# Group-norm statistics moved one batch earlier, tap-matrix building split between two engines, and the start-up clear of the image buffers narrowed

A Trainium2 kernel in raw Bass, reviewed for correctness before it was run.

## The reference

~~~python
import numpy as np
import jax
import jax.numpy as jnp
def _softmax(x, axis=-1):
    return jax.nn.softmax(x, axis=axis)
def _gelu(x):
    return jax.nn.gelu(x, approximate=True)
def _silu(x):
    return jax.nn.silu(x)
def _sigmoid(x):
    return jax.nn.sigmoid(x)
def _layernorm(x, axis=-1, eps=1e-05):
    m = jnp.mean(x, axis=axis, keepdims=True)
    v = jnp.var(x, axis=axis, keepdims=True)
    return (x - m) / jnp.sqrt(v + eps)
def _scatter_add(tgt, idx, src, axis=0):
    return tgt.at[idx].add(src)
def _segment_sum(src, seg, n):
    return jax.ops.segment_sum(src, seg, n)
kernel_name = 'mk_conv_preact_d1_conv_nchw64_r2_b7154a'
def setup_inputs(seed: int=0):
    np.random.seed(seed)
    _w = jnp.asarray
    def _rec_inputs():
        import jax
        import jax.numpy as jnp
        _gk = jax.random.key(seed)
        x = -7.109e-05 + 0.9999 * jax.random.normal(jax.random.fold_in(_gk, 1), (16, 32, 128, 128), jnp.float32)
        return x
    x = _rec_inputs()
    def _L0_conv_setup():
        import jax, jax.numpy as jnp
        from jax import lax
        import numpy as np
        B, C, H, W = (16, 32, 128, 128)
        K = 3
        PAD = (K - 1) // 2
        key = jax.random.key(seed)
        ks = jax.random.split(key, 5)
        x = jax.random.normal(ks[0], (B, C, H, W), dtype=jnp.float32)
        w1 = jax.random.normal(ks[1], (C * K * K, C), dtype=jnp.float32) * 0.1
        b1 = jax.random.normal(ks[2], (C * K * K,), dtype=jnp.float32) * 0.1
        fscale = jax.random.normal(ks[3], (C,), dtype=jnp.float32) * 0.1
        conv_bias = jax.random.normal(ks[4], (C,), dtype=jnp.float32) * 0.1
        return {'x': x, 'w1': w1, 'b1': b1, 'fscale': fscale, 'conv_bias': conv_bias}
    _L0_conv_all = _L0_conv_setup()
    _L0_conv_in = {k: v for k, v in _L0_conv_all.items() if k in ('w1', 'b1', 'fscale', 'conv_bias')}
    del _L0_conv_all
    return {'x': x, 'L0_conv_w1': _L0_conv_in['w1'], 'L0_conv_b1': _L0_conv_in['b1'], 'L0_conv_fscale': _L0_conv_in['fscale'], 'L0_conv_conv_bias': _L0_conv_in['conv_bias']}
def reference(x, L0_conv_w1, L0_conv_b1, L0_conv_fscale, L0_conv_conv_bias):
    import jax
    import jax.numpy as jnp
    def _L0_conv_ref(x, w1, b1, fscale, conv_bias):
        import jax, jax.numpy as jnp
        from jax import lax
        import numpy as np
        B, C, H, W = (16, 32, 128, 128)
        K = 3
        PAD = (K - 1) // 2
        b, c, h, w = x.shape
        avg = x.mean(axis=(2, 3))
        dyn = avg @ w1.T + b1
        wk = jax.nn.sigmoid(dyn).reshape(b * c, 1, K, K)
        xf = x.reshape(1, b * c, h, w)
        y = lax.conv_general_dilated(xf, wk, window_strides=(1, 1), padding=[(PAD, PAD), (PAD, PAD)], feature_group_count=b * c, dimension_numbers=('NCHW', 'OIHW', 'NCHW'))
        y = y.reshape(b, c, h, w) + conv_bias[None, :, None, None]
        fs = fscale[None, :, None, None]
        return (x - y) * fs * x + y
    def _gn(v, G=32, eps=1e-05):
        B_, C_, H_, W_ = v.shape
        g = v.reshape(B_, G, C_ // G, H_, W_)
        m = jnp.mean(g, axis=(2, 3, 4), keepdims=True)
        s = jnp.var(g, axis=(2, 3, 4), keepdims=True)
        return ((g - m) / jnp.sqrt(s + eps)).reshape(v.shape)
    def _ln_c(v, eps=1e-06):
        m = jnp.mean(v, axis=1, keepdims=True)
        s = jnp.var(v, axis=1, keepdims=True)
        return (v - m) / jnp.sqrt(s + eps)
    def _ln_t(v, eps=1e-05):
        m = jnp.mean(v, axis=-1, keepdims=True)
        s = jnp.var(v, axis=-1, keepdims=True)
        return (v - m) / jnp.sqrt(s + eps)
    def _to_tokens(v):
        B_, C_, H_, W_ = v.shape
        return v.reshape(B_, C_, H_ * W_).transpose(0, 2, 1)
    def _from_tokens(t, like):
        B_, C_, H_, W_ = like.shape
        return t.transpose(0, 2, 1).reshape(B_, C_, H_, W_)
    x = x + _L0_conv_ref(_gn(x), L0_conv_w1, L0_conv_b1, L0_conv_fscale, L0_conv_conv_bias)
    return x
_drawn_inputs = setup_inputs
def setup_inputs(seed=0):
    import zlib
    import numpy as np
    out = dict(_drawn_inputs(seed))
    spreads = {}
    factors = {}
    for name, (base, spread) in spreads.items():
        noise = np.random.default_rng([zlib.crc32(name.encode()), seed]).standard_normal(out[name].shape)
        drawn = base * np.exp(spread * noise) if base else spread * noise
        out[name] = jnp.asarray(drawn.astype(out[name].dtype))
    for name, factor in factors.items():
        out[name] = (out[name] * factor).astype(out[name].dtype)
    return out
~~~

## The kernel before

This version passed the check below.

~~~python
from contextlib import ExitStack
import numpy as np
import concourse.bass as bass
from concourse import mybir
F32 = mybir.dt.float32
F16 = mybir.dt.float16
ALU = mybir.AluOpType
ACT = mybir.ActivationFunctionType
AX_X = mybir.AxisListType.X
B, C, H, W = 16, 32, 128, 128
TAPS = 3
ROWS, HALO, SLOTS = 16, 2, 7
BLOCKS = H // ROWS
GROUPS = -(-C // SLOTS)
BODY = ROWS * SLOTS
PARTS = BODY + HALO * SLOTS
OUTS = BODY + SLOTS
CHANS = SLOTS * GROUPS
FULL = C - GROUPS * (SLOTS - 1)
SPAN = BLOCKS * W
HALF = SPAN // 2
PADDED = W + 2
IMAGE = H * W
EPS = 1e-5
TAP_SCALE = 64.0
VARIANTS = 2 * TAPS
TAP_COLS = -(-OUTS // TAPS) * TAPS
SETS = TAPS * TAPS
XBUFS = 4
LAPS = (B - XBUFS) // XBUFS
LOADS = SLOTS + HALO + 1
STORES = SLOTS + GROUPS + 2
_AT = {}
_N = 0
for _name, _width in (("average", PARTS), ("band", TAP_COLS), ("centre", GROUPS * SETS), ("spread", TAPS * CHANS),
                      ("phase", PARTS), ("own", SLOTS)):
    _AT[_name] = (_N, _N + _width)
    _N += _width
CONST_COLS = _N
def place():
    p = np.arange(PARTS)
    slot = np.where(p < BODY, p // ROWS, (p - BODY) % SLOTS)
    row = np.where(p < BODY, p % ROWS, ROWS + (p - BODY) // SLOTS)
    return slot, row
def constants():
    slot, row = place()
    own = slot[:, None] == np.arange(SLOTS)[None, :]
    same = slot[:, None] == slot[None, :]
    body = (np.arange(PARTS) < BODY)[:, None]
    near = np.abs(row[:, None] - row[None, :]) <= 1
    phase = (slot + row) % TAPS
    c = np.zeros((PARTS, CONST_COLS), np.float32)
    def put(name, value):
        a, b = _AT[name]
        c[:value.shape[0], a:b] = value.reshape(value.shape[0], -1)
    put("average", (same & body) / np.float32(ROWS))
    band = np.zeros((PARTS, TAP_COLS), np.float32)
    band[:, :OUTS] = (same & near)[:, :OUTS]
    put("band", band)
    centre = np.zeros((PARTS, GROUPS, TAPS, TAPS), np.float32)
    for p in range(PARTS):
        centre[p, :, 1, phase[p]] = -1.0
    put("centre", centre)
    spread = np.zeros((PARTS, TAPS, SLOTS, GROUPS), np.float32)
    spread[:, :, :, :] = (own & (row == 0)[:, None])[:, None, :, None]
    put("spread", spread)
    ph = np.zeros((TAPS * CHANS, PARTS), np.float32)
    for q in range(TAPS):
        ph[q * CHANS:(q + 1) * CHANS] = phase[None, :] == q
    put("phase", ph)
    put("own", own.astype(np.float32))
    return c
def lay_out(w1, b1, fscale, conv_bias):
    slot, row = place()
    phase = (slot + row) % TAPS
    w = np.zeros((CHANS, TAPS, TAPS, CHANS), np.float32)
    w[:C, :, :, :C] = w1.reshape(C, TAPS, TAPS, C)
    w = w.reshape(SLOTS, GROUPS, TAPS, TAPS, CHANS)
    b = np.zeros((CHANS, TAPS, TAPS), np.float32)
    b[:C] = b1.reshape(C, TAPS, TAPS)
    b = b.reshape(SLOTS, GROUPS, TAPS, TAPS)
    wr = np.zeros((TAPS, CHANS, GROUPS, TAPS, TAPS, SLOTS), np.float32)
    br = np.zeros((PARTS, GROUPS, TAPS, TAPS), np.float32)
    for q in range(TAPS):
        for ph in range(TAPS):
            tap = (ph - q + 1) % TAPS
            wr[ph, :, :, :, q, :] = w[:, :, tap].transpose(3, 1, 2, 0)
            mine = phase == ph
            br[mine, :, :, q] = b[slot[mine], :, tap, :]
    gate = np.zeros((2, CHANS), np.float32)
    gate[0, :C] = fscale
    gate[1, :C] = conv_bias
    gate = gate.reshape(2, SLOTS, GROUPS)[:, slot].transpose(1, 0, 2)
    return (wr.reshape(TAPS * CHANS, -1), br.reshape(PARTS, -1), np.ascontiguousarray(gate.reshape(PARTS, -1)))
def build(nc, x, w1r, b1r, gate, const, out):
    with ExitStack() as ctx:
        def sb(name, shape, dt=F32):
            return ctx.enter_context(nc.sbuf_tensor(name, shape, dt))
        def ps(name, shape):
            return ctx.enter_context(nc.psum_tensor(name, shape, F32))
        def sem(name):
            return ctx.enter_context(nc.semaphore(name))
        cst = sb("cst", [PARTS, CONST_COLS])
        w1s = sb("w1s", [TAPS * CHANS, GROUPS * SETS * SLOTS])
        b1s = sb("b1s", [PARTS, GROUPS * SETS])
        gates = sb("gates", [PARTS, 2, GROUPS])
        band = sb("band", [PARTS, TAP_COLS], F16)
        ones = sb("ones", [PARTS, PARTS])
        numbers = sb("numbers", [PARTS, 4, GROUPS])
        minus_half, eps, inv_scale, tap_scale = (numbers[:, k] for k in range(4))
        neg_fs = sb("neg_fs", [PARTS, GROUPS])
        bias64 = sb("bias64", [PARTS, GROUPS])
        def const_of(name, parts=PARTS):
            a, b = _AT[name]
            return cst[0:parts, a:b]
        xs = sb("xs", [PARTS, XBUFS, GROUPS, SPAN])
        z_hi = sb("z_hi", [PARTS, 2, GROUPS, BLOCKS, PADDED], F16)
        z_lo = sb("z_lo", [PARTS, 2, GROUPS, BLOCKS, PADDED], F16)
        taps = sb("taps", [PARTS, 2, GROUPS, VARIANTS, 128], F16)
        gate_t = sb("gate_t", [PARTS, 2, SPAN])
        gated = sb("gated", [PARTS, 2, SPAN])
        halves = sb("halves", [PARTS, GROUPS, 2, 6])
        row_stats = sb("row_stats", [PARTS, GROUPS, 2])
        neg_mean = sb("neg_mean", [PARTS, 2, GROUPS])
        moments = sb("moments", [PARTS, 2, GROUPS])
        square = sb("square", [PARTS, GROUPS])
        zstats = sb("zstats", [PARTS, 2, GROUPS])
        var_eps = sb("var_eps", [PARTS, GROUPS])
        rstd = sb("rstd", [PARTS, 2, GROUPS])
        rstd64 = sb("rstd64", [PARTS, GROUPS])
        gate_scale = sb("gate_scale", [PARTS, 2, GROUPS])
        gate_part = sb("gate_part", [PARTS, GROUPS])
        gate_bias = sb("gate_bias", [PARTS, 2, GROUPS])
        skip_scale = sb("skip_scale", [PARTS, 2, GROUPS])
        skip_bias = sb("skip_bias", [PARTS, 2, GROUPS])
        avg = sb("avg", [PARTS, GROUPS])
        avg_cols = sb("avg_cols", [PARTS, TAPS * CHANS])
        avg_rows = sb("avg_rows", [TAPS * CHANS, PARTS])
        own_dyn = sb("own_dyn", [PARTS, GROUPS * SETS, SLOTS])
        dyn_sum = sb("dyn_sum", [PARTS, GROUPS * SETS])
        dyn = sb("dyn", [PARTS, GROUPS * SETS])
        sig = sb("sig", [PARTS, GROUPS * SETS])
        less_one = sb("less_one", [PARTS, GROUPS * SETS])
        tap = sb("tap", [PARTS, GROUPS, SETS])
        tap_split = sb("tap_split", [PARTS, 2, GROUPS, 2, SETS], F16)
        conv_ps = ps("conv_ps", [128, 2, 2, 512])
        stat_ps = ps("stat_ps", [128, 512])
        avg_ps = ps("avg_ps", [128, 512])
        dyn_ps = ps("dyn_ps", [128, 512])
        x_loaded = [sem(f"x_loaded{i}") for i in range(XBUFS)]
        x_stored = [sem(f"x_stored{i}") for i in range(XBUFS)]
        params_loaded = sem("params_loaded")
        consts_loaded = sem("consts_loaded")
        slots_zeroed = sem("slots_zeroed")
        pads_zeroed = sem("pads_zeroed")
        ones_set = sem("ones_set")
        gate_params_set = sem("gate_params_set")
        band_set = sem("band_set")
        halves_done = sem("halves_done")
        rows_done = sem("rows_done")
        mean_done = sem("mean_done")
        neg_mean_ready = sem("neg_mean_ready")
        dev_ready = sem("dev_ready")
        square_ready = sem("square_ready")
        moments_ready = sem("moments_ready")
        zstats_done = sem("zstats_done")
        zstats_copied = sem("zstats_copied")
        var_eps_ready = sem("var_eps_ready")
        rstd_ready = sem("rstd_ready")
        avg_ready = sem("avg_ready")
        avg_cols_ready = sem("avg_cols_ready")
        gate_scale_ready = sem("gate_scale_ready")
        gate_part_ready = sem("gate_part_ready")
        affine_ready = sem("affine_ready")
        avg_rows_done = sem("avg_rows_done")
        avg_rows_ready = sem("avg_rows_ready")
        dyn_done = sem("dyn_done")
        own_dyn_ready = sem("own_dyn_ready")
        dyn_sum_ready = sem("dyn_sum_ready")
        dyn_ready = sem("dyn_ready")
        sig_ready = sem("sig_ready")
        less_one_ready = sem("less_one_ready")
        tap_ready = sem("tap_ready")
        tap_hi_ready = sem("tap_hi_ready")
        tap_split_ready = sem("tap_split_ready")
        taps_ready = sem("taps_ready")
        z_hi_ready = sem("z_hi_ready")
        z_lo_ready = sem("z_lo_ready")
        conv_done = sem("conv_done")
        gate_ready = sem("gate_ready")
        skip_ready = sem("skip_ready")
        gated_ready = sem("gated_ready")
        out_ready = sem("out_ready")
        block = ctx.enter_context(nc.Block())
        def at_least(eng, s, value):
            if not isinstance(value, int) or value > 0:
                eng.wait_ge(s, value)
        def batch(lap, v):
            return XBUFS * lap + 1 + v
        def uses(lap, v):
            return lap + (1 + v) // XBUFS + 1
        def in_batches(v_and_after, lap):
            return not isinstance(lap, int) or 0 <= XBUFS * lap + 1 + v_and_after < B
        def schedule(eng, step):
            for v in range(-XBUFS, 0):
                step(0, v)
            with eng.Fori(0, LAPS) as lap:
                for v in range(XBUFS):
                    step(lap, v)
            for v in range(B - 1 - XBUFS * LAPS):
                step(LAPS, v)
        @block.sync
        def _(sp):
            sp.dma_start(cst[:], const).then_inc(consts_loaded, 16)
            sp.dma_start(w1s[:], w1r).then_inc(params_loaded, 16)
            sp.dma_start(b1s[:], b1r).then_inc(params_loaded, 16)
            sp.dma_start(gates[:].rearrange("p a g -> p (a g)"), gate).then_inc(params_loaded, 16)
            def dram(image, row, dims, v):
                return bass.AP(v.tensor, v.offset + image * IMAGE + row * W, dims)
            def load(lap, v):
                i, buf = batch(lap, v), (1 + v) % XBUFS
                if i is not None and not (isinstance(i, int) and i < XBUFS):
                    sp.wait_ge(x_stored[buf], 16 * STORES * (uses(lap, v) - 1))
                src = x[i]
                tile = xs[:, buf, :, :].rearrange("p g (k w) -> p (g k) w", w=W)
                for c in range(SLOTS):
                    n = BLOCKS * (GROUPS if c < SLOTS - 1 else FULL)
                    sp.dma_start(tile[ROWS * c:ROWS * (c + 1), 0:n, :],
                                 dram(GROUPS * c, 0, [[W, ROWS], [ROWS * W, n], [1, W]], src)).then_inc(x_loaded[buf], 16)
                for h in range(HALO):
                    p = BODY + SLOTS * h
                    n = BLOCKS * GROUPS
                    sp.dma_start(tile[p:p + SLOTS - 1, 0:n, :],
                                 dram(0, ROWS + h, [[GROUPS * IMAGE, SLOTS - 1], [ROWS * W, n], [1, W]], src)
                                 ).then_inc(x_loaded[buf], 16)
                n = BLOCKS * FULL - 1
                sp.dma_start(tile[BODY + SLOTS - 1:PARTS:SLOTS, 0:n, :],
                             dram(GROUPS * (SLOTS - 1), ROWS, [[W, HALO], [ROWS * W, n], [1, W]], src)
                             ).then_inc(x_loaded[buf], 16)
            def store(lap, v):
                i, buf = batch(lap, v), (1 + v) % XBUFS
                sp.wait_ge(out_ready, GROUPS * i + GROUPS)
                dst = out[i]
                tile = xs[:, buf, :, :].rearrange("p g (k w) -> p (g k) w", w=W)
                for c in range(SLOTS):
                    n = BLOCKS * (GROUPS if c < SLOTS - 1 else FULL)
                    sp.dma_start(dram(GROUPS * c, 1, [[W, ROWS - 1], [ROWS * W, n], [1, W]], dst),
                                 tile[ROWS * c + 1:ROWS * (c + 1), 0:n, :]).then_inc(x_stored[buf], 16)
                for g in range(GROUPS):
                    m = SLOTS if g < FULL else SLOTS - 1
                    sp.dma_start(dram(g, ROWS, [[GROUPS * IMAGE, m], [ROWS * W, BLOCKS - 1], [1, W]], dst),
                                 tile[BODY:BODY + m, BLOCKS * g:BLOCKS * (g + 1) - 1, :]).then_inc(x_stored[buf], 16)
                top = xs[:, buf, :, 0:W]
                sp.dma_start(dram(0, 0, [[GROUPS * IMAGE, SLOTS - 1], [IMAGE, GROUPS], [1, W]], dst),
                             top[0:ROWS * (SLOTS - 1):ROWS, :, :]).then_inc(x_stored[buf], 16)
                sp.dma_start(dram(GROUPS * (SLOTS - 1), 0, [[IMAGE, 1], [IMAGE, FULL], [1, W]], dst),
                             top[ROWS * (SLOTS - 1):ROWS * (SLOTS - 1) + 1, 0:FULL, :]).then_inc(x_stored[buf], 16)
            sp.wait_ge(slots_zeroed, XBUFS)
            def step(lap, v):
                if in_batches(v + 3, lap):
                    load(lap, v + 3)
                if in_batches(v, lap):
                    store(lap, v)
            schedule(sp, step)
            for buf in range(XBUFS):
                sp.wait_ge(x_stored[buf], 16 * STORES * (B // XBUFS))
        @block.tensor
        def _(pe):
            pe.wait_ge(consts_loaded, 16)
            pe.wait_ge(params_loaded, 48)
            pe.wait_ge(ones_set, 1)
            def mean(lap, v):
                i = batch(lap, v)
                pe.wait_ge(rows_done, i + 1)
                nc.tensor.matmul(stat_ps[0:PARTS, 0:GROUPS], const_of("average"), row_stats[:, :, 0],
                                 start=True, stop=True).then_inc(mean_done, 1)
            def spread_stats(lap, v):
                i = batch(lap, v)
                pe.wait_ge(moments_ready, i + 1)
                nc.tensor.matmul(stat_ps[0:PARTS, 0:2 * GROUPS], const_of("average"),
                                 moments[:].rearrange("p a g -> p (a g)"), start=True, stop=True).then_inc(zstats_done, 1)
            def averages(lap, v):
                i = batch(lap, v)
                pe.wait_ge(avg_cols_ready, i + 1)
                nc.tensor.matmul(avg_ps[0:TAPS * CHANS, 0:PARTS], avg_cols[:], ones[:],
                                 start=True, stop=True).then_inc(avg_rows_done, 1)
            def dynamics(lap, v):
                i = batch(lap, v)
                pe.wait_ge(avg_rows_ready, i + 1)
                nc.tensor.matmul(dyn_ps[0:PARTS, 0:GROUPS * SETS * SLOTS], avg_rows[:], w1s[:],
                                 start=True, stop=True).then_inc(dyn_done, 1)
            def conv(lap, v, g):
                i, par = batch(lap, v), (1 + v) % 2
                n = GROUPS * i + g
                acc = conv_ps[:, (par + g) % 2]
                at_least(pe, gated_ready, n - 1)
                pe.wait_ge(taps_ready, n + 1)
                pe.wait_ge(z_hi_ready, n + 1)
                pe.wait_ge(z_lo_ready, n + 1)
                products = [(half, z, dw) for half, z in ((0, z_hi), (0, z_lo), (1, z_hi)) for dw in range(TAPS)]
                for at, (half, z, dw) in enumerate(products):
                    first, last = at == 0, at == len(products) - 1
                    for bank, off, k0, k1, parts in ((0, 0, 0, 4, PARTS), (1, 0, 4, 7, PARTS), (1, 3 * W, 7, 8, BODY)):
                        mm = nc.tensor.matmul(acc[:, bank, off:off + (k1 - k0) * W],
                                              taps[0:parts, par, g, half * TAPS + dw, :],
                                              z[0:parts, par, g, k0:k1, dw:dw + W],
                                              start=first and off == 0, stop=last, skip_group_check=True)
                mm.then_inc(conv_done, 1)
            def step(lap, v):
                now, nxt = in_batches(v, lap), in_batches(v + 1, lap)
                for s in range(GROUPS):
                    if nxt and s < 4:
                        (mean, spread_stats, averages, dynamics)[s](lap, v + 1)
                    if now:
                        conv(lap, v, s)
            schedule(pe, step)
        @block.vector
        def _(dve):
            for buf in range(XBUFS):
                nc.vector.memset(xs[:, buf], 0.0).then_inc(slots_zeroed, 1)
            dve.wait_ge(consts_loaded, 16)
            nc.vector.tensor_copy(band[:], const_of("band")).then_inc(band_set, 1)
            def bn(lap, v, g):
                i, buf = batch(lap, v), (1 + v) % XBUFS
                if g == 0:
                    dve.wait_ge(x_loaded[buf], 16 * LOADS * uses(lap, v))
                for h in range(2):
                    ins = nc.vector.bn_stats(halves[:, g, h, :], xs[:, buf, g, h * HALF:(h + 1) * HALF])
                ins.then_inc(halves_done, 1)
            def rows(lap, v):
                for g in range(GROUPS):
                    ins = nc.vector.bn_aggr(row_stats[:, g, :], halves[:, g].rearrange("p h s -> p (h s)"))
                ins.then_inc(rows_done, 1)
            def about_mean(lap, v):
                i, par = batch(lap, v), (1 + v) % 2
                dve.wait_ge(mean_done, i + 1)
                nc.vector.tensor_scalar(neg_mean[:, par], stat_ps[0:PARTS, 0:GROUPS], -1.0, None,
                                        ALU.mult).then_inc(neg_mean_ready, 1)
                dve.wait_ge(neg_mean_ready, i + 1)
                nc.vector.tensor_tensor(moments[:, 0], row_stats[:, :, 0], neg_mean[:, par],
                                        ALU.add).then_inc(dev_ready, 1)
                dve.wait_ge(dev_ready, i + 1)
                nc.vector.tensor_tensor(square[:], moments[:, 0], moments[:, 0], ALU.mult).then_inc(square_ready, 1)
                dve.wait_ge(square_ready, i + 1)
                nc.vector.tensor_tensor(moments[:, 1], row_stats[:, :, 1], square[:], ALU.add).then_inc(moments_ready, 1)
            def avg_of_phase(lap, v):
                i = batch(lap, v)
                dve.wait_ge(avg_rows_done, i + 1)
                nc.vector.tensor_tensor(avg_rows[:], avg_ps[0:TAPS * CHANS, 0:PARTS], const_of("phase", TAPS * CHANS),
                                        ALU.mult).then_inc(avg_rows_ready, 1)
            def own_taps(lap, v):
                i = batch(lap, v)
                dve.wait_ge(dyn_done, i + 1)
                nc.vector.tensor_tensor(own_dyn[:], dyn_ps[0:PARTS, 0:GROUPS * SETS * SLOTS].rearrange("p (a c) -> p a c", c=SLOTS),
                                        const_of("own").unsqueeze(1).to_broadcast([PARTS, GROUPS * SETS, SLOTS]),
                                        ALU.mult).then_inc(own_dyn_ready, 1)
                dve.wait_ge(own_dyn_ready, i + 1)
                nc.vector.tensor_reduce(dyn_sum[:], own_dyn[:], AX_X, ALU.add).then_inc(dyn_sum_ready, 1)
                dve.wait_ge(dyn_sum_ready, i + 1)
                nc.vector.tensor_tensor(dyn[:], dyn_sum[:], b1s[:], ALU.add).then_inc(dyn_ready, 1)
            def low(lap, v, g):
                i, par, buf = batch(lap, v), (1 + v) % 2, (1 + v) % XBUFS
                n = GROUPS * i + g
                at_least(dve, conv_done, n + 1 - 2 * GROUPS)
                dve.wait_ge(z_hi_ready, n + 1)
                nc.vector.scalar_tensor_tensor(
                    out=z_lo[:, par, g, :, 1:W + 1], in0=xs[:, buf, g].rearrange("p (k w) -> p k w", w=W),
                    scalar=neg_mean[:, par, g:g + 1], in1=z_hi[:, par, g, :, 1:W + 1],
                    op0=ALU.add, op1=ALU.subtract).then_inc(z_lo_ready, 1)
            def gate_conv(lap, v, g):
                i, par = batch(lap, v), (1 + v) % 2
                n, odd = GROUPS * i + g, ((1 + v) % 2 + g) % 2
                dve.wait_ge(gate_ready, n + 1)
                at_least(dve, out_ready, n - 1)
                dve.wait_ge(conv_done, n + 1)
                nc.vector.scalar_tensor_tensor(
                    out=gated[0:OUTS, odd].rearrange("p (h n) -> p h n", h=2), in0=conv_ps[0:OUTS, odd],
                    scalar=bias64[0:OUTS, g:g + 1], in1=gate_t[0:OUTS, odd].rearrange("p (h n) -> p h n", h=2),
                    op0=ALU.add, op1=ALU.mult).then_inc(gated_ready, 1)
            def step(lap, v):
                now, nxt, stats = in_batches(v, lap), in_batches(v + 1, lap), in_batches(v + 2, lap)
                for s in range(GROUPS):
                    if nxt and s == 0:
                        about_mean(lap, v + 1)
                    if nxt and s == 2:
                        avg_of_phase(lap, v + 1)
                    if nxt and s == 3:
                        own_taps(lap, v + 1)
                    if nxt:
                        low(lap, v + 1, s)
                    if stats:
                        bn(lap, v + 2, s)
                    if stats and s == GROUPS - 1:
                        dve.wait_ge(halves_done, GROUPS * (batch(lap, v + 2) + 1))
                    if now:
                        gate_conv(lap, v, s)
                if stats:
                    rows(lap, v + 2)
            dve.wait_ge(gate_params_set, 2)
            dve.wait_ge(params_loaded, 48)
            dve.wait_ge(slots_zeroed, XBUFS)
            dve.wait_ge(pads_zeroed, 6)
            schedule(dve, step)
        @block.scalar
        def _(act):
            act.wait_ge(pads_zeroed, 6)
            act.wait_ge(gate_params_set, 2)
            def high(lap, v, g):
                i, par, buf = batch(lap, v), (1 + v) % 2, (1 + v) % XBUFS
                n = GROUPS * i + g
                if g == 0:
                    act.wait_ge(neg_mean_ready, i + 1)
                at_least(act, conv_done, n + 1 - 2 * GROUPS)
                nc.scalar.activation(z_hi[:, par, g, :, 1:W + 1], xs[:, buf, g].rearrange("p (k w) -> p k w", w=W),
                                     ACT.Identity, bias=neg_mean[:, par, g:g + 1]).then_inc(z_hi_ready, 1)
            def gate_and_skip(lap, v, g):
                i, par, buf = batch(lap, v), (1 + v) % 2, (1 + v) % XBUFS
                n, odd = GROUPS * i + g, ((1 + v) % 2 + g) % 2
                if g == 0:
                    act.wait_ge(affine_ready, 3 * (i + 1))
                at_least(act, gated_ready, n - 1)
                nc.scalar.activation(gate_t[:, odd], xs[:, buf, g], ACT.Identity, bias=gate_bias[:, par, g:g + 1],
                                     scale=gate_scale[:, par, g:g + 1]).then_inc(gate_ready, 1)
                act.wait_ge(z_lo_ready, n + 1)
                nc.scalar.activation(xs[:, buf, g], xs[:, buf, g], ACT.Identity, bias=skip_bias[:, par, g:g + 1],
                                     scale=skip_scale[:, par, g:g + 1]).then_inc(skip_ready, 1)
            def step(lap, v):
                now, nxt = in_batches(v, lap), in_batches(v + 1, lap)
                for s in range(GROUPS):
                    if nxt:
                        high(lap, v + 1, s)
                    if nxt and s == 1:
                        act.wait_ge(zstats_done, batch(lap, v + 1) + 1)
                        nc.scalar.copy(zstats[:].rearrange("p a g -> p (a g)"),
                                       stat_ps[0:PARTS, 0:2 * GROUPS]).then_inc(zstats_copied, 1)
                    if now:
                        gate_and_skip(lap, v, s)
                    if nxt and s == 3:
                        act.wait_ge(dyn_ready, batch(lap, v + 1) + 1)
                        nc.scalar.activation(sig[:], dyn[:], ACT.Sigmoid).then_inc(sig_ready, 1)
            schedule(act, step)
        @block.gpsimd
        def _(pool):
            for par in range(2):
                for z in (z_hi, z_lo):
                    nc.gpsimd.memset(z[:, par, :, :, 0:PADDED:W + 1].rearrange("p g k e -> p (g k) e"), 0.0).then_inc(pads_zeroed, 1)
                nc.gpsimd.memset(taps[:, par, :, :, TAP_COLS:].rearrange("p g t c -> p (g t) c"), 0.0).then_inc(pads_zeroed, 1)
            nc.gpsimd.memset(ones[:], 1.0).then_inc(ones_set, 1)
            for tile, number in ((minus_half, -0.5), (eps, EPS), (inv_scale, 1.0 / TAP_SCALE), (tap_scale, TAP_SCALE)):
                nc.gpsimd.memset(tile, number).then_inc(ones_set, 1)
            pool.wait_ge(params_loaded, 48)
            nc.gpsimd.tensor_scalar(neg_fs[:], gates[:, 0], -1.0 / TAP_SCALE, 0.0, ALU.mult, ALU.add).then_inc(gate_params_set, 1)
            nc.gpsimd.tensor_scalar(bias64[:], gates[:, 1], TAP_SCALE, 0.0, ALU.mult, ALU.add).then_inc(gate_params_set, 1)
            pool.wait_ge(consts_loaded, 16)
            pool.wait_ge(ones_set, 5)
            pool.wait_ge(gate_params_set, 2)
            pool.wait_ge(band_set, 1)
            def scales(lap, v):
                i, par = batch(lap, v), (1 + v) % 2
                pool.wait_ge(zstats_copied, i + 1)
                nc.gpsimd.tensor_tensor(var_eps[:], zstats[:, 1], eps, ALU.add).then_inc(var_eps_ready, 1)
                pool.wait_ge(var_eps_ready, i + 1)
                nc.gpsimd.tensor_tensor(rstd[:, par], var_eps[:], minus_half, ALU.pow).then_inc(rstd_ready, 1)
                pool.wait_ge(rstd_ready, i + 1)
                nc.gpsimd.tensor_tensor(avg[:], zstats[:, 0], rstd[:, par], ALU.mult).then_inc(avg_ready, 1)
                nc.gpsimd.tensor_tensor(gate_scale[:, par], neg_fs[:], rstd[:, par], ALU.mult).then_inc(gate_scale_ready, 1)
                pool.wait_ge(avg_ready, i + 1)
                nc.gpsimd.tensor_tensor(avg_cols[:].rearrange("p (a g) -> p a g", g=GROUPS),
                                        const_of("spread").rearrange("p (a g) -> p a g", g=GROUPS),
                                        avg[:].unsqueeze(1).to_broadcast([PARTS, TAPS * SLOTS, GROUPS]),
                                        ALU.mult).then_inc(avg_cols_ready, 1)
                pool.wait_ge(gate_scale_ready, i + 1)
                pool.wait_ge(neg_mean_ready, i + 1)
                nc.gpsimd.tensor_tensor(gate_part[:], gate_scale[:, par], neg_mean[:, par], ALU.mult).then_inc(gate_part_ready, 1)
                nc.gpsimd.tensor_tensor(skip_bias[:, par], rstd[:, par], neg_mean[:, par], ALU.mult).then_inc(affine_ready, 1)
                nc.gpsimd.tensor_scalar(skip_scale[:, par], rstd[:, par], 1.0, 0.0, ALU.add, ALU.add).then_inc(affine_ready, 1)
                pool.wait_ge(gate_part_ready, i + 1)
                nc.gpsimd.tensor_tensor(gate_bias[:, par], gate_part[:], inv_scale, ALU.add).then_inc(affine_ready, 1)
            def split_taps(lap, v):
                i, par = batch(lap, v), (1 + v) % 2
                pool.wait_ge(rstd_ready, i + 1)
                nc.gpsimd.tensor_tensor(rstd64[:], rstd[:, par], tap_scale, ALU.mult).then_inc(less_one_ready, 1)
                pool.wait_ge(sig_ready, i + 1)
                nc.gpsimd.tensor_tensor(less_one[:], sig[:], const_of("centre"), ALU.add).then_inc(less_one_ready, 1)
                pool.wait_ge(less_one_ready, 2 * (i + 1))
                nc.gpsimd.tensor_tensor(tap[:], less_one[:].rearrange("p (g t) -> p g t", g=GROUPS),
                                        rstd64[:].unsqueeze(2).to_broadcast([PARTS, GROUPS, SETS]), ALU.mult).then_inc(tap_ready, 1)
                pool.wait_ge(tap_ready, i + 1)
                nc.gpsimd.tensor_tensor(tap_split[:, par, :, 0, :], tap[:], ones[:, 0:GROUPS * SETS].rearrange("p (g t) -> p g t", g=GROUPS),
                                        ALU.mult).then_inc(tap_hi_ready, 1)
                pool.wait_ge(tap_hi_ready, i + 1)
                nc.gpsimd.tensor_tensor(tap_split[:, par, :, 1, :], tap[:], tap_split[:, par, :, 0, :],
                                        ALU.subtract).then_inc(tap_split_ready, 1)
            def matrices(lap, v, g):
                i, par = batch(lap, v), (1 + v) % 2
                pool.wait_ge(tap_split_ready, i + 1)
                shape = [PARTS, VARIANTS, TAP_COLS // TAPS, TAPS]
                nc.gpsimd.tensor_tensor(
                    taps[:, par, g, :, 0:TAP_COLS].rearrange("p t (a q) -> p t a q", q=TAPS),
                    band[:].rearrange("p (a q) -> p a q", q=TAPS).unsqueeze(1).to_broadcast(shape),
                    tap_split[:, par, g].rearrange("p h (d q) -> p (h d) q", q=TAPS).unsqueeze(2).to_broadcast(shape),
                    ALU.mult).then_inc(taps_ready, 1)
            def add_skip(lap, v, g):
                i, buf = batch(lap, v), (1 + v) % XBUFS
                n, odd = GROUPS * i + g, ((1 + v) % 2 + g) % 2
                pool.wait_ge(skip_ready, n + 1)
                pool.wait_ge(gated_ready, n + 1)
                nc.gpsimd.tensor_tensor(xs[0:OUTS, buf, g], xs[0:OUTS, buf, g], gated[0:OUTS, odd],
                                        ALU.add).then_inc(out_ready, 1)
            def step(lap, v):
                now, nxt = in_batches(v, lap), in_batches(v + 1, lap)
                for s in range(GROUPS):
                    if now and s < GROUPS - 1:
                        matrices(lap, v, s + 1)
                    if nxt and s == 1:
                        scales(lap, v + 1)
                    if nxt and s == 3:
                        split_taps(lap, v + 1)
                    if nxt and s == GROUPS - 1:
                        matrices(lap, v + 1, 0)
                    if now:
                        add_skip(lap, v, s)
            schedule(pool, step)
def kernel(x, L0_conv_w1, L0_conv_b1, L0_conv_fscale, L0_conv_conv_bias):
    from concourse import bacc
    from concourse.bass_utils import run_bass_kernel_spmd
    w1r, b1r, gate = lay_out(np.asarray(L0_conv_w1), np.asarray(L0_conv_b1), np.asarray(L0_conv_fscale),
                             np.asarray(L0_conv_conv_bias))
    arrays = {"x": np.ascontiguousarray(x), "w1r": w1r, "b1r": b1r, "gate": gate, "const": constants()}
    nc = bacc.Bacc("TRN2", target_bir_lowering=False, num_devices=1)
    ins = [nc.dram_tensor(n, a.shape, mybir.dt.from_np(a.dtype), kind="ExternalInput").ap() for n, a in arrays.items()]
    out = nc.dram_tensor("out", (B, C, H, W), F32, kind="ExternalOutput").ap()
    build(nc, *ins, out)
    return run_bass_kernel_spmd(nc, [arrays], core_ids=[0]).results[0]["out"]
~~~

## The change

The kernel fuses a group norm, a per-channel dynamic 3x3 convolution, a gate and a skip over 16 images, with hand-placed semaphores on five engines. The change computes the statistics of an image two steps ahead instead of one, so that the averages, dynamic taps and tap splits of the next image start early in a step, and it gives the per-image scale tensors four buffers to allow this. The banded tap matrices of odd groups are now built on the Vector engine and those of even groups on GpSimd, each with its own semaphore. The start-up clear of `xs` now covers only `xs[LAST_SLOT:PARTS, buf, FULL - 1:GROUPS]`, so most first loads need no wait.

~~~diff
--- before.py
+++ after.py
@@ -14,8 +14,9 @@
 GROUPS = -(-C // SLOTS)
 BODY = ROWS * SLOTS
 PARTS = BODY + HALO * SLOTS
 OUTS = BODY + SLOTS
+LAST_SLOT = ROWS * (SLOTS - 1)
 CHANS = SLOTS * GROUPS
 FULL = C - GROUPS * (SLOTS - 1)
 SPAN = BLOCKS * W
 HALF = SPAN // 2
@@ -25,8 +26,10 @@
 TAP_SCALE = 64.0
 VARIANTS = 2 * TAPS
 TAP_COLS = -(-OUTS // TAPS) * TAPS
 SETS = TAPS * TAPS
+EVEN, ODD = list(range(0, GROUPS, 2)), list(range(1, GROUPS, 2))
+TAPS_BY = [(EVEN, ODD)[g % 2] for g in range(GROUPS)]
 XBUFS = 4
 LAPS = (B - XBUFS) // XBUFS
 LOADS = SLOTS + HALO + 1
 STORES = SLOTS + GROUPS + 2
@@ -125,15 +128,15 @@
         moments = sb("moments", [PARTS, 2, GROUPS])
         square = sb("square", [PARTS, GROUPS])
         zstats = sb("zstats", [PARTS, 2, GROUPS])
         var_eps = sb("var_eps", [PARTS, GROUPS])
-        rstd = sb("rstd", [PARTS, 2, GROUPS])
+        rstd = sb("rstd", [PARTS, XBUFS, GROUPS])
         rstd64 = sb("rstd64", [PARTS, GROUPS])
-        gate_scale = sb("gate_scale", [PARTS, 2, GROUPS])
+        gate_scale = sb("gate_scale", [PARTS, XBUFS, GROUPS])
         gate_part = sb("gate_part", [PARTS, GROUPS])
-        gate_bias = sb("gate_bias", [PARTS, 2, GROUPS])
-        skip_scale = sb("skip_scale", [PARTS, 2, GROUPS])
-        skip_bias = sb("skip_bias", [PARTS, 2, GROUPS])
+        gate_bias = sb("gate_bias", [PARTS, XBUFS, GROUPS])
+        skip_scale = sb("skip_scale", [PARTS, XBUFS, GROUPS])
+        skip_bias = sb("skip_bias", [PARTS, XBUFS, GROUPS])
         avg = sb("avg", [PARTS, GROUPS])
         avg_cols = sb("avg_cols", [PARTS, TAPS * CHANS])
         avg_rows = sb("avg_rows", [TAPS * CHANS, PARTS])
         own_dyn = sb("own_dyn", [PARTS, GROUPS * SETS, SLOTS])
@@ -182,9 +185,9 @@
         less_one_ready = sem("less_one_ready")
         tap_ready = sem("tap_ready")
         tap_hi_ready = sem("tap_hi_ready")
         tap_split_ready = sem("tap_split_ready")
-        taps_ready = sem("taps_ready")
+        taps_ready = [sem("even_taps_ready"), sem("odd_taps_ready")]
         z_hi_ready = sem("z_hi_ready")
         z_lo_ready = sem("z_lo_ready")
         conv_done = sem("conv_done")
         gate_ready = sem("gate_ready")
@@ -208,8 +211,17 @@
                 for v in range(XBUFS):
                     step(lap, v)
             for v in range(B - 1 - XBUFS * LAPS):
                 step(LAPS, v)
+        def matrices(eng, lap, v, g):
+            i, par = batch(lap, v), (1 + v) % 2
+            eng.wait_ge(tap_split_ready, i + 1)
+            shape = [PARTS, VARIANTS, TAP_COLS // TAPS, TAPS]
+            eng.tensor_tensor(
+                taps[:, par, g, :, 0:TAP_COLS].rearrange("p t (a q) -> p t a q", q=TAPS),
+                band[:].rearrange("p (a q) -> p a q", q=TAPS).unsqueeze(1).to_broadcast(shape),
+                tap_split[:, par, g].rearrange("p h (d q) -> p (h d) q", q=TAPS).unsqueeze(2).to_broadcast(shape),
+                ALU.mult).then_inc(taps_ready[g % 2], 1)
         @block.sync
         def _(sp):
             sp.dma_start(cst[:], const).then_inc(consts_loaded, 16)
             sp.dma_start(w1s[:], w1r).then_inc(params_loaded, 16)
@@ -218,14 +230,16 @@
             def dram(image, row, dims, v):
                 return bass.AP(v.tensor, v.offset + image * IMAGE + row * W, dims)
             def load(lap, v):
                 i, buf = batch(lap, v), (1 + v) % XBUFS
-                if i is not None and not (isinstance(i, int) and i < XBUFS):
+                if not isinstance(i, int) or i >= XBUFS:
                     sp.wait_ge(x_stored[buf], 16 * STORES * (uses(lap, v) - 1))
                 src = x[i]
                 tile = xs[:, buf, :, :].rearrange("p g (k w) -> p (g k) w", w=W)
                 for c in range(SLOTS):
                     n = BLOCKS * (GROUPS if c < SLOTS - 1 else FULL)
+                    if c == SLOTS - 1 and isinstance(i, int) and i < XBUFS:
+                        sp.wait_ge(slots_zeroed, i + 1)
                     sp.dma_start(tile[ROWS * c:ROWS * (c + 1), 0:n, :],
                                  dram(GROUPS * c, 0, [[W, ROWS], [ROWS * W, n], [1, W]], src)).then_inc(x_loaded[buf], 16)
                 for h in range(HALO):
                     p = BODY + SLOTS * h
@@ -254,9 +268,8 @@
                 sp.dma_start(dram(0, 0, [[GROUPS * IMAGE, SLOTS - 1], [IMAGE, GROUPS], [1, W]], dst),
                              top[0:ROWS * (SLOTS - 1):ROWS, :, :]).then_inc(x_stored[buf], 16)
                 sp.dma_start(dram(GROUPS * (SLOTS - 1), 0, [[IMAGE, 1], [IMAGE, FULL], [1, W]], dst),
                              top[ROWS * (SLOTS - 1):ROWS * (SLOTS - 1) + 1, 0:FULL, :]).then_inc(x_stored[buf], 16)
-            sp.wait_ge(slots_zeroed, XBUFS)
             def step(lap, v):
                 if in_batches(v + 3, lap):
                     load(lap, v + 3)
                 if in_batches(v, lap):
@@ -293,9 +306,10 @@
                 i, par = batch(lap, v), (1 + v) % 2
                 n = GROUPS * i + g
                 acc = conv_ps[:, (par + g) % 2]
                 at_least(pe, gated_ready, n - 1)
-                pe.wait_ge(taps_ready, n + 1)
+                order = TAPS_BY[g].index(g)
+                pe.wait_ge(taps_ready[g % 2], len(TAPS_BY[g]) * i + order + 1)
                 pe.wait_ge(z_hi_ready, n + 1)
                 pe.wait_ge(z_lo_ready, n + 1)
                 products = [(half, z, dw) for half, z in ((0, z_hi), (0, z_lo), (1, z_hi)) for dw in range(TAPS)]
                 for at, (half, z, dw) in enumerate(products):
@@ -306,19 +320,25 @@
                                               z[0:parts, par, g, k0:k1, dw:dw + W],
                                               start=first and off == 0, stop=last, skip_group_check=True)
                 mm.then_inc(conv_done, 1)
             def step(lap, v):
-                now, nxt = in_batches(v, lap), in_batches(v + 1, lap)
+                now, nxt, stats = in_batches(v, lap), in_batches(v + 1, lap), in_batches(v + 2, lap)
                 for s in range(GROUPS):
-                    if nxt and s < 4:
-                        (mean, spread_stats, averages, dynamics)[s](lap, v + 1)
+                    if nxt and s == 0:
+                        averages(lap, v + 1)
+                    if nxt and s == 1:
+                        dynamics(lap, v + 1)
+                    if stats and s == 3:
+                        mean(lap, v + 2)
+                    if stats and s == 4:
+                        spread_stats(lap, v + 2)
                     if now:
                         conv(lap, v, s)
             schedule(pe, step)
         @block.vector
         def _(dve):
             for buf in range(XBUFS):
-                nc.vector.memset(xs[:, buf], 0.0).then_inc(slots_zeroed, 1)
+                nc.vector.memset(xs[LAST_SLOT:PARTS, buf, FULL - 1:GROUPS], 0.0).then_inc(slots_zeroed, 1)
             dve.wait_ge(consts_loaded, 16)
             nc.vector.tensor_copy(band[:], const_of("band")).then_inc(band_set, 1)
             def bn(lap, v, g):
                 i, buf = batch(lap, v), (1 + v) % XBUFS
@@ -380,23 +400,26 @@
             def step(lap, v):
                 now, nxt, stats = in_batches(v, lap), in_batches(v + 1, lap), in_batches(v + 2, lap)
                 for s in range(GROUPS):
                     if nxt and s == 0:
-                        about_mean(lap, v + 1)
-                    if nxt and s == 2:
                         avg_of_phase(lap, v + 1)
-                    if nxt and s == 3:
+                    if nxt and s == 1:
                         own_taps(lap, v + 1)
+                    if stats and s == 3:
+                        about_mean(lap, v + 2)
+                    if stats:
+                        for g in ((0, 1), (2,), (3, 4), (), ())[s]:
+                            bn(lap, v + 2, g)
+                    if stats and s == 2:
+                        dve.wait_ge(halves_done, GROUPS * (batch(lap, v + 2) + 1))
                     if nxt:
                         low(lap, v + 1, s)
-                    if stats:
-                        bn(lap, v + 2, s)
-                    if stats and s == GROUPS - 1:
-                        dve.wait_ge(halves_done, GROUPS * (batch(lap, v + 2) + 1))
+                    if stats and s == 2:
+                        rows(lap, v + 2)
+                    if nxt and s >= 3:
+                        matrices(nc.vector, lap, v + 1, ODD[s - 3])
                     if now:
                         gate_conv(lap, v, s)
-                if stats:
-                    rows(lap, v + 2)
             dve.wait_ge(gate_params_set, 2)
             dve.wait_ge(params_loaded, 48)
             dve.wait_ge(slots_zeroed, XBUFS)
             dve.wait_ge(pads_zeroed, 6)
@@ -413,30 +436,30 @@
                 at_least(act, conv_done, n + 1 - 2 * GROUPS)
                 nc.scalar.activation(z_hi[:, par, g, :, 1:W + 1], xs[:, buf, g].rearrange("p (k w) -> p k w", w=W),
                                      ACT.Identity, bias=neg_mean[:, par, g:g + 1]).then_inc(z_hi_ready, 1)
             def gate_and_skip(lap, v, g):
-                i, par, buf = batch(lap, v), (1 + v) % 2, (1 + v) % XBUFS
+                i, buf = batch(lap, v), (1 + v) % XBUFS
                 n, odd = GROUPS * i + g, ((1 + v) % 2 + g) % 2
                 if g == 0:
                     act.wait_ge(affine_ready, 3 * (i + 1))
                 at_least(act, gated_ready, n - 1)
-                nc.scalar.activation(gate_t[:, odd], xs[:, buf, g], ACT.Identity, bias=gate_bias[:, par, g:g + 1],
-                                     scale=gate_scale[:, par, g:g + 1]).then_inc(gate_ready, 1)
+                nc.scalar.activation(gate_t[:, odd], xs[:, buf, g], ACT.Identity, bias=gate_bias[:, buf, g:g + 1],
+                                     scale=gate_scale[:, buf, g:g + 1]).then_inc(gate_ready, 1)
                 act.wait_ge(z_lo_ready, n + 1)
-                nc.scalar.activation(xs[:, buf, g], xs[:, buf, g], ACT.Identity, bias=skip_bias[:, par, g:g + 1],
-                                     scale=skip_scale[:, par, g:g + 1]).then_inc(skip_ready, 1)
+                nc.scalar.activation(xs[:, buf, g], xs[:, buf, g], ACT.Identity, bias=skip_bias[:, buf, g:g + 1],
+                                     scale=skip_scale[:, buf, g:g + 1]).then_inc(skip_ready, 1)
             def step(lap, v):
-                now, nxt = in_batches(v, lap), in_batches(v + 1, lap)
+                now, nxt, stats = in_batches(v, lap), in_batches(v + 1, lap), in_batches(v + 2, lap)
                 for s in range(GROUPS):
                     if nxt:
                         high(lap, v + 1, s)
-                    if nxt and s == 1:
-                        act.wait_ge(zstats_done, batch(lap, v + 1) + 1)
+                    if stats and s == 4:
+                        act.wait_ge(zstats_done, batch(lap, v + 2) + 1)
                         nc.scalar.copy(zstats[:].rearrange("p a g -> p (a g)"),
                                        stat_ps[0:PARTS, 0:2 * GROUPS]).then_inc(zstats_copied, 1)
                     if now:
                         gate_and_skip(lap, v, s)
-                    if nxt and s == 3:
+                    if nxt and s == 1:
                         act.wait_ge(dyn_ready, batch(lap, v + 1) + 1)
                         nc.scalar.activation(sig[:], dyn[:], ACT.Sigmoid).then_inc(sig_ready, 1)
             schedule(act, step)
         @block.gpsimd
@@ -455,32 +478,32 @@
             pool.wait_ge(ones_set, 5)
             pool.wait_ge(gate_params_set, 2)
             pool.wait_ge(band_set, 1)
             def scales(lap, v):
-                i, par = batch(lap, v), (1 + v) % 2
+                i, par, buf = batch(lap, v), (1 + v) % 2, (1 + v) % XBUFS
                 pool.wait_ge(zstats_copied, i + 1)
                 nc.gpsimd.tensor_tensor(var_eps[:], zstats[:, 1], eps, ALU.add).then_inc(var_eps_ready, 1)
                 pool.wait_ge(var_eps_ready, i + 1)
-                nc.gpsimd.tensor_tensor(rstd[:, par], var_eps[:], minus_half, ALU.pow).then_inc(rstd_ready, 1)
+                nc.gpsimd.tensor_tensor(rstd[:, buf], var_eps[:], minus_half, ALU.pow).then_inc(rstd_ready, 1)
                 pool.wait_ge(rstd_ready, i + 1)
-                nc.gpsimd.tensor_tensor(avg[:], zstats[:, 0], rstd[:, par], ALU.mult).then_inc(avg_ready, 1)
-                nc.gpsimd.tensor_tensor(gate_scale[:, par], neg_fs[:], rstd[:, par], ALU.mult).then_inc(gate_scale_ready, 1)
+                nc.gpsimd.tensor_tensor(avg[:], zstats[:, 0], rstd[:, buf], ALU.mult).then_inc(avg_ready, 1)
+                nc.gpsimd.tensor_tensor(gate_scale[:, buf], neg_fs[:], rstd[:, buf], ALU.mult).then_inc(gate_scale_ready, 1)
                 pool.wait_ge(avg_ready, i + 1)
                 nc.gpsimd.tensor_tensor(avg_cols[:].rearrange("p (a g) -> p a g", g=GROUPS),
                                         const_of("spread").rearrange("p (a g) -> p a g", g=GROUPS),
                                         avg[:].unsqueeze(1).to_broadcast([PARTS, TAPS * SLOTS, GROUPS]),
                                         ALU.mult).then_inc(avg_cols_ready, 1)
                 pool.wait_ge(gate_scale_ready, i + 1)
                 pool.wait_ge(neg_mean_ready, i + 1)
-                nc.gpsimd.tensor_tensor(gate_part[:], gate_scale[:, par], neg_mean[:, par], ALU.mult).then_inc(gate_part_ready, 1)
-                nc.gpsimd.tensor_tensor(skip_bias[:, par], rstd[:, par], neg_mean[:, par], ALU.mult).then_inc(affine_ready, 1)
-                nc.gpsimd.tensor_scalar(skip_scale[:, par], rstd[:, par], 1.0, 0.0, ALU.add, ALU.add).then_inc(affine_ready, 1)
+                nc.gpsimd.tensor_tensor(gate_part[:], gate_scale[:, buf], neg_mean[:, par], ALU.mult).then_inc(gate_part_ready, 1)
+                nc.gpsimd.tensor_tensor(skip_bias[:, buf], rstd[:, buf], neg_mean[:, par], ALU.mult).then_inc(affine_ready, 1)
+                nc.gpsimd.tensor_scalar(skip_scale[:, buf], rstd[:, buf], 1.0, 0.0, ALU.add, ALU.add).then_inc(affine_ready, 1)
                 pool.wait_ge(gate_part_ready, i + 1)
-                nc.gpsimd.tensor_tensor(gate_bias[:, par], gate_part[:], inv_scale, ALU.add).then_inc(affine_ready, 1)
+                nc.gpsimd.tensor_tensor(gate_bias[:, buf], gate_part[:], inv_scale, ALU.add).then_inc(affine_ready, 1)
             def split_taps(lap, v):
-                i, par = batch(lap, v), (1 + v) % 2
+                i, par, buf = batch(lap, v), (1 + v) % 2, (1 + v) % XBUFS
                 pool.wait_ge(rstd_ready, i + 1)
-                nc.gpsimd.tensor_tensor(rstd64[:], rstd[:, par], tap_scale, ALU.mult).then_inc(less_one_ready, 1)
+                nc.gpsimd.tensor_tensor(rstd64[:], rstd[:, buf], tap_scale, ALU.mult).then_inc(less_one_ready, 1)
                 pool.wait_ge(sig_ready, i + 1)
                 nc.gpsimd.tensor_tensor(less_one[:], sig[:], const_of("centre"), ALU.add).then_inc(less_one_ready, 1)
                 pool.wait_ge(less_one_ready, 2 * (i + 1))
                 nc.gpsimd.tensor_tensor(tap[:], less_one[:].rearrange("p (g t) -> p g t", g=GROUPS),
@@ -490,35 +513,26 @@
                                         ALU.mult).then_inc(tap_hi_ready, 1)
                 pool.wait_ge(tap_hi_ready, i + 1)
                 nc.gpsimd.tensor_tensor(tap_split[:, par, :, 1, :], tap[:], tap_split[:, par, :, 0, :],
                                         ALU.subtract).then_inc(tap_split_ready, 1)
-            def matrices(lap, v, g):
-                i, par = batch(lap, v), (1 + v) % 2
-                pool.wait_ge(tap_split_ready, i + 1)
-                shape = [PARTS, VARIANTS, TAP_COLS // TAPS, TAPS]
-                nc.gpsimd.tensor_tensor(
-                    taps[:, par, g, :, 0:TAP_COLS].rearrange("p t (a q) -> p t a q", q=TAPS),
-                    band[:].rearrange("p (a q) -> p a q", q=TAPS).unsqueeze(1).to_broadcast(shape),
-                    tap_split[:, par, g].rearrange("p h (d q) -> p (h d) q", q=TAPS).unsqueeze(2).to_broadcast(shape),
-                    ALU.mult).then_inc(taps_ready, 1)
             def add_skip(lap, v, g):
                 i, buf = batch(lap, v), (1 + v) % XBUFS
                 n, odd = GROUPS * i + g, ((1 + v) % 2 + g) % 2
                 pool.wait_ge(skip_ready, n + 1)
                 pool.wait_ge(gated_ready, n + 1)
                 nc.gpsimd.tensor_tensor(xs[0:OUTS, buf, g], xs[0:OUTS, buf, g], gated[0:OUTS, odd],
                                         ALU.add).then_inc(out_ready, 1)
             def step(lap, v):
-                now, nxt = in_batches(v, lap), in_batches(v + 1, lap)
+                now, nxt, stats = in_batches(v, lap), in_batches(v + 1, lap), in_batches(v + 2, lap)
                 for s in range(GROUPS):
-                    if now and s < GROUPS - 1:
-                        matrices(lap, v, s + 1)
-                    if nxt and s == 1:
-                        scales(lap, v + 1)
+                    if now and s < 2:
+                        matrices(nc.gpsimd, lap, v, EVEN[1 + s])
+                    if nxt and s == 2:
+                        split_taps(lap, v + 1)
                     if nxt and s == 3:
-                        split_taps(lap, v + 1)
-                    if nxt and s == GROUPS - 1:
-                        matrices(lap, v + 1, 0)
+                        matrices(nc.gpsimd, lap, v + 1, EVEN[0])
+                    if stats and s == 4:
+                        scales(lap, v + 2)
                     if now:
                         add_skip(lap, v, s)
             schedule(pool, step)
 def kernel(x, L0_conv_w1, L0_conv_b1, L0_conv_fscale, L0_conv_conv_bias):
~~~

## The check

The check is the build for the chip, then a run in the instruction-level simulator with its race detector on. The run must end, and the outputs must be finite and agree with the reference within bounds. The ways it can end:

A. it passes
B. a data race: two accesses to the same memory (SBUF, PSUM or DRAM) that nothing orders, a PSUM bank conflict among them
C. a semaphore race: a wait that different increments can meet, or an increment or clear that is not ordered with a wait and can change what the wait sees
D. deadlock or hang: instructions wait on each other for ever, whether the build finds the cycle, the simulator stops, or the run times out
E. NaN or inf turns up in an output or on the way
F. wrong values: finite, but they differ from the reference by more than the check allows
G. a read of memory that was never written or still holds another tile's data, or an access out of bounds
H. the build refuses the kernel: no space, an operand or instruction that the hardware rules do not allow, or a check of the builder such as low-precision accumulation
I. the chip stops the program with an error

## The review, before the run

Below, step j has image j as `now`, j+1 as `nxt` and j+2 as `stats`. GROUPS=5, PARTS=126, FULL=2, LAST_SLOT=96.

**Narrowed memset.**
- Slots 0–5 load all 40 blocks on partitions 0–95. Slot 6 loads 16 blocks (groups 0–1) on 96–111.
- Halo loads fill 112–117 and 119–124 completely. Partitions 118 and 125 get blocks 0–14.
- What remains is groups 2–4 on 96–111, 118 and 125, plus block 15 on 118 and 125. All of it lies inside `xs[LAST_SLOT:PARTS, buf, FULL - 1:GROUPS]`, so nothing unwritten is read.
- Loads that overlap the memset begin at `c == SLOTS - 1`, behind `sp.wait_ge(slots_zeroed, i + 1)`; the halo loads follow on the same queue. Earlier loads touch only partitions below 96. Prologue images 0–3 use buffers 0–3, matching the memset order.

**Split `taps_ready`.**
- GpSimd builds groups 0, 2, 4 of an image in that order (step j-1 s=3, then step j s=0 and 1). DVE builds groups 1 and 3 at step j-1 s=3 and 4.
- `len(TAPS_BY[g]) * i + order + 1` gives 3i+1, 3i+2, 3i+3 and 2i+1, 2i+2, which match. Each semaphore has one incrementing engine.
- Reuse of `taps[par]`: DVE has passed `conv_done` for all of image j-1 before it builds j+1. GpSimd has passed `gated_ready` for the image it overwrites.
- `tap_split[par]`: `split_taps(j+1)` follows `add_skip(j-1, 4)`, which is after every convolution that consumed those taps.
- DVE reads `band` without a direct wait on `band_set`. GpSimd waited for it before any `tap_split_ready`, and DVE waits on that.
- DVE uses the same three-free-dimension pattern that GpSimd used.

**`neg_mean` keeps two buffers.** `about_mean(j+2)` at s=3 overwrites image j.
- ACT `high(j)` is covered by the `z_hi_ready` waits in `low(j)`.
- GpSimd `scales(j)` is covered by `affine_ready` 3(j+1), then `gate_ready`, then `gate_conv(j,0)`.
- `low(j)` is earlier on DVE itself, and the `rows_done` to `mean_done` chain follows it.

**Scale tensors.** `scales(j+2)` now runs while ACT still uses image j, so two buffers would race. With XBUFS=4 it overwrites image j-2, whose `skip_ready` GpSimd has already seen.

**`stat_ps`.** `mean(j+2)` must follow ACT's copy for j+1. PE runs `averages(j+1)` first, which waits on `avg_cols_ready`, produced after `zstats_copied`. This also holds in the prologue steps before j=0, where no convolution runs. `spread_stats` waits for `moments_ready`, after DVE's read. No bank is shared unordered.

**Single buffers.**
- `zstats`, `avg` and `avg_cols`: the next write follows `spread_stats(j+3)`, which PE issues after `averages(j+2)`.
- `dyn` and `sig`: DVE's `matrices` waits on `tap_split_ready`, after `sig` is read.
- `halves`: `about_mean` waits on `mean_done` before the next `bn`.
- `moments`: the next `mean_done` comes after `spread_stats` on PE.

**Deadlock.** The tightest chain in a step is DVE `own_taps` (s=1), ACT sigmoid (end of s=1), Pool `split_taps` (s=2), DVE `matrices` (s=3). Each link needs only earlier positions on the other engines. The second chain is `rows` (s=2), PE `mean` (s=3), `about_mean` (s=3), PE `spread_stats` (s=4), ACT copy (s=4), Pool `scales` (s=4), `averages` (next s=0). It closes without a cycle. `gate_conv(j,4)` needs `add_skip(j,2)`, which follows `split_taps`, already satisfied.

**Trips.** The prologue starts stats at j=-2. The loop covers j=1..12 and the tail j=13..15; image 15 gets its stats at j=13.

**Numerics.** The arithmetic is unchanged, and padded channels stay zero.

**Least trusted place.** `gate_part` has one buffer. The write in `scales(j+3)` follows the read in `scales(j+2)` with no direct wait on `affine_ready`. Both are on GpSimd over the same partitions, and the `less_one_ready` wait in `split_taps(j+2)` on later GpSimd instructions lies between, so it is ordered.

Chances: A 88, B 5, C 1, D 2, E 0.5, F 1.5, G 1, H 1, I 0.

Forecast: A

## The result

The version passed the check.

## Why

Steps are counted as in the review: in step j, image j is `now`, j+1 is `nxt` and j+2 is `stats`. Only one run of this version is shown, and it passed. The slips named below were not run.

**Scale tensors.** `scales(j+2)` runs at s=4 of step j. At that point ACT still has `gate_and_skip(j, 4)` to issue, which reads `gate_scale[:, buf, ...]`. With four buffers the write lands where image j-2 was. GpSimd has already met `pool.wait_ge(skip_ready, n + 1)` for that whole image. With the old two buffers the write would land on image j's own values, and nothing would order it with ACT's last reads.

**`neg_mean` stays at two buffers.** `about_mean(j+2)` at s=3 replaces image j's column.
- ACT's reads are behind `dve.wait_ge(z_hi_ready, n + 1)` in `low`.
- GpSimd's reads are behind `act.wait_ge(affine_ready, 3 * (i + 1))`, then `gate_ready`, then `gate_conv(j, 0)` on the same Vector queue.

**Tap matrices.** Two engines now build them, but each semaphore has one builder. GpSimd posts groups 0, 2, 4 and the Vector engine posts 1, 3. The waits are 3i+1 to 3i+3 and 2i+1 to 2i+2. With one shared count, group 1 alone could satisfy the wait for group 0. The band is 0 or 1 and the taps are already fp16, so the product is exact on either engine.

**`stat_ps`.** `mean(j+2)` overwrites what ACT copied for j+1. PE first issues `averages(j+1)`, whose `avg_cols_ready` comes after `zstats_copied`.

**Narrowed clear.** Partitions 118 and 125 receive 15 blocks (`n = BLOCKS * FULL - 1`), so block 15, the last of group 1, depends on the memset. The slice `FULL - 1:GROUPS` includes it. Starting at `FULL` would have left it unwritten when `bn_stats` reads it. Loads into partitions 96 and above follow `sp.wait_ge(slots_zeroed, i + 1)` on the same queue.

**Progress.** In code order, the Vector engine issues `rows` at s=2, PE issues `mean` at s=3, and ACT waits for `zstats_done` at s=4. Had the ACT copy for j+2 been put at s=1, ACT would wait there before `gate_and_skip(j, 1)`. The Vector engine would wait for that gate in `gate_conv(j, 1)`, before reaching `rows`. That is a hang.

**Not settled.** `gate_part` has one buffer. Before the change, `add_skip` led back to `affine_ready` for the last reader before the next write. Now ACT takes that wait a step too late, so no semaphore names this reader before the overwrite. Read and write are both on GpSimd over the same partitions, and the detector accepted them. The run does not say whether it did so by queue order or by a later wait.

## On a chip

The reuse of `gate_part` rests on GpSimd's own waits on later GpSimd instructions between the read and the overwrite, such as `less_one_ready` in `split_taps(j+2)`; in the Trainium skill's "GPSIMD Engine Reference" each core serves its own 16 partitions of every instruction and starts the next when its share is done, so the completion of a later instruction should cover the read, but no chip run is shown. The odd tap matrices are now two-SBUF-input Vector instructions beside GpSimd instructions that read SBUF, which the Trainium skill's "SBUF — State Buffer" says block one another; that affects time, and whether the change is faster is not shown.

## The review in hindsight

The forecast was right. The deciding step was tracing each reader of a two-step-ahead value to the engine that overwrites it, above all "With XBUFS=4 it overwrites image j-2, whose `skip_ready` GpSimd has already seen" and the `affine_ready` chain for `neg_mean`.

One step is looser than it reads. On `gate_part` the review says the `less_one_ready` wait "lies between, so it is ordered". That wait counts later GpSimd instructions, not the reader of `gate_part`. It orders the reader only if GpSimd instructions finish in order, which the review did not state. The review also does not mention that the earlier version had a real semaphore chain there, through `add_skip` and ACT's wait on `affine_ready`, which the move to two steps ahead removed.

## What to carry to other kernels

When a producer is moved a step earlier, list every buffer it writes and find the last reader of the old contents at the new position; here some buffers needed more copies, while `neg_mean` already had a chain that still closed. When work on one semaphore is split between two engines, give each engine its own semaphore and recount the waits per image. When a clear is narrowed, compare it with the exact blocks the loads leave out, including a load that is one block short. Moving a producer ahead of a wait can also take away an ordering that another buffer relied on, so recheck the single-buffered temporaries.
